# A change to a kernel

A Trainium2 kernel in raw Bass. Each change is traced through the code before it is run; then its result is given, and at the end why.

## The inputs

From the reference program:

~~~python
kernel_name = 'mk_xattn_ffn_d1_seqx_r8_8ed88a'
~~~

The reference program's inputs, by name, type and shape:

~~~text
x: float32 [8, 56, 128]
ctx_1024: float32 [8, 1500, 128]
L0_xattn_Wq: float32 [128, 1024]
L0_xattn_Wkv: float32 [128, 2048]
L0_xattn_Wo: float32 [1024, 128]
L0_xattn_g_in: float32 [128]
L0_xattn_g_out: float32 [128]
L0_xattn_null_kv: float32 [2, 64]
L0_ffn_w_gate: float32 [512, 128]
L0_ffn_w_up: float32 [512, 128]
L0_ffn_w_down: float32 [128, 512]
~~~

## The kernel

This version passes the check below. Parts that the changes do not touch are left out, as marked.

~~~python
from contextlib import ExitStack
import concourse.bass as bass
from concourse import mybir
ALU = mybir.AluOpType
ACT = mybir.ActivationFunctionType
AX = mybir.AxisListType
F32 = mybir.dt.float32
F32R = mybir.dt.float32r
BF16 = mybir.dt.bfloat16
P = 128
B, N, D = 8, 56, 128
M = 1500
H, DH = 16, 64
INNER = H * DH
FF = 512
PAIRS = H // 2
QT = P // H
TILES = N // QT
ROWS = TILES * P
CH, CR = 12, 125
BANK, BANKS = 500, 3
CB = CH // BANKS
NB = 2
GROUPS = B // NB
GR = NB * N
SLOTS = NB * TILES
# ... lines 27 to 30 left out
ROUND = 1.5 * 2.0 ** 23
SCALE = DH ** -0.5
START = [("copy", "wqT0", ("probsT", 0)), ("copy", "wqT1", ("probsT", 1)),
         ("copy", "wkT0", ("probsT", 2)), ("copy", "wkT1", ("probsT", 0)),
         ("copy", "wf0", ("probsT", 1)), ("copy", "wf1", ("probsT", 2)),
         ("copy", "wf2", ("probsT", 0)), ("copy", "wf3", ("probsT", 1)),
         ("split", "ct0", ("scores", 0)), ("split", "ct1", ("scores", 1)), ("split", "ct2", ("scores", 2)),
         ("read", "xT", ("attn", 0)), ("read", "wnk", ("side", 0)),
         ("split", "qk0", ("scores", 0)), ("read", "n0", ("attn", 0)),
         ("split", "qk1", ("scores", 1)), ("read", "n1", ("side", 0)),
# ... lines 41 to 45 left out
FOLD = [(8, 0, "qk0"), (8, 1, "qk1"), (9, 0, "qk2"), (9, 1, "qk3")]
FINISH = [(6, 1, "u0"), (7, 0, "u1"), (7, 1, "o"), (10, 1, "xt"), (11, 0, "gate"), (11, 1, "up"),
          (13, 0, "ht"), (13, 1, "down")]
WEIGHTS = [(3, 1, "wsum"), (5, 0, "wgT"), (6, 0, "wuT"), (7, 0, "wdT"), (7, 1, "nvoT"), (10, 1, "nvo")]
# ... lines 50 to 55 stand in the diff
def steps_at(kind, u, place):
    steps = WEIGHTS if kind == "first" else FINISH
    if kind == "last":
        steps = steps + [x for x in PREP if x[0] < TILES]
    else:
        steps = steps + FOLD + (PREP_FIRST if kind == "first" else PREP)
    return [n for s, p, n in steps if (s, p) == (u, place)]
def steps_of(kind):
    return [n for u in range(SLOTS) for place in (0, 1) for n in steps_at(kind, u, place)]
N_FIRST, N_MIDDLE = len(steps_of("first")), len(steps_of("middle"))
N_SPLIT = len(PREP) + len(FOLD)
class Sides:
    def __init__(self, kind, g):
        self.n = self.split = 0
        self.base = 0 if kind == "first" else N_FIRST + N_MIDDLE * (g - 1)
        self.split_base = N_SPLIT * g
        if kind == "end":
# ... lines 73 to 77 left out
def part_columns(kind, j, second):
    at = P * (TA_LAST if kind == "last" and j == NB - 1 else TA)
    return (at, ROWS) if second else (0, at)
def last_bank_at(v):
    return 2 * (v % AHEAD)
def wait(eng, semaphore, value):
    if isinstance(value, int) and value <= 0:
        return
    eng.wait_ge(semaphore, value)
# ... lines 87 to 90 left out
def build(nc, x, ctx, Wq, Wkv, Wo, g_in, g_out, null_kv, w_gate, w_up, w_down,
          identity, query_of, half_of, head_window, head_of, out):
    with ExitStack() as stack:
# ... lines 94 to 97 left out
        def sem(name):
            return stack.enter_context(nc.semaphore(name))
        scores = psum("scores", [P, BANKS, 512])
        probsT = psum("probsT", [P, CH, P])
# ... lines 102 to 107 stand in the diff
        ctxT_hi = sb("ctxT_hi", [P, 2, M], F32R)
        ctxT_lo = sb("ctxT_lo", [P, 2, M], F32R)
        qk_hi = sb("qk_hi", [P, 2, ROWS], F32R)
        qk_lo = sb("qk_lo", [P, 2, ROWS], F32R)
        qk_next = sb("qk_next", [P, ROWS])
        probs = sb("probs", [P, 2, M + 4])
        pT_hi = sb("pT_hi", [P, CH, ROWS], F32R)
        pT_lo = sb("pT_lo", [P, CH, ROWS], F32R)
        attnT = sb("attnT", [P, NB * ROWS])
        null_probs = sb("null_probs", [P, GROUPS * SLOTS])
        null_sel = sb("null_sel", [P, SLOTS, QT])
# ... lines 119 to 124 left out
        ff_q = sb("ff_q", [P, FF], BF16)
        work = sb("work", [P, 9 * D])
        uT = work[:, 0:PAIRS * GR].rearrange("p (h n) -> p h n", h=PAIRS)
        x2 = work[:, 0:D]
        hqT = work[:, D:3 * D].bitcast(BF16).rearrange("p (k n) -> p k n", n=P)
        yq = work[:, 3 * D:3 * D + D // 2].bitcast(BF16)
        yqT = work[:, 3 * D + D // 2:4 * D].bitcast(BF16)
        hidden = work[0:GR, 4 * D:8 * D]
        z = work[:, 8 * D:9 * D]
        ident = sb("ident", [P, P])
# ... lines 135 to 161 left out
        rstd = sb("rstd", [P, GROUPS])
# ... lines 163 to 170 left out
        wmean = sb("wmean", [P, 3])
# ... lines 172 to 190 left out
        side_filled = sem("side_filled")
        side_drained = sem("side_drained")
        side_rounded = sem("side_rounded")
        side_tanh = sem("side_tanh")
# ... lines 195 to 198 left out
        maxima_found = sem("maxima_found")
        neg_max_ready = sem("neg_max_ready")
        exp_done = sem("exp_done")
# ... lines 202 to 207 stand in the diff
        pT_hi_ready = sem("pT_hi_ready")
        pT_lo_ready = sem("pT_lo_ready")
        attn_ready = sem("attn_ready")
        attn_drained = sem("attn_drained")
# ... lines 212 to 218 left out
        rounding_asked = sem("rounding_asked")
        pool_step = sem("pool_step")
        scales_ready = sem("scales_ready")
        null_sel_ready = sem("null_sel_ready")
        rows_quantised = sem("rows_quantised")
# ... lines 224 to 237 left out
        def _(sp):
            sp.dma_start(xin[0:GR, :, :], x_rows.rearrange("(g p) d -> p g d", p=GR)).then_inc(x_loaded, 16)
            sp.dma_start(ident[:], identity).then_inc(ident_loaded, 16)
            sp.dma_start(wq, Wq).then_inc(wq_loaded, 16)
            sp.dma_start(wk, Wkv[:, 0:INNER]).then_inc(wk_loaded, 16)
            sp.dma_start(raw[0:CR, :, :], ctx_v[0]).then_inc(ctx_loaded, 16)
# ... lines 244 to 250 left out
            def load(batch, transposed, count):
# ... lines 252 to 255 left out
                sp.dma_start(raw[0:CR, :, :], src).then_inc(ctx_loaded, 16)
            def store(group, kind):
                down = Sides(kind, group + 1).base + \
                    (steps_of(kind).index("down") if kind != "end" else len(FINISH) - 1)
                sp.wait_ge(side_drained, down + 1)
# ... lines 261 to 291 left out
        def _(pool):
# ... lines 293 to 296 left out
            def split_low(batch, par):
                pool.wait_ge(ctx_split, 2 * batch + 1)
                pool.tensor_tensor(ctx_lo[0:CR, par, :, :], raw[0:CR, :, :], ctx_hi[0:CR, par, :, :].bitcast(F32),
                                   ALU.subtract).then_inc(ctx_split, 1)
# ... lines 301 to 304 left out
            def normalise(g, u):
                s, par = SLOTS * g + u, u % 2
# ... lines 307 to 309 left out
                pool.tensor_tensor(null_out, probs[:, par, M:M + 1], inv, ALU.mult).then_inc(probs_ready, 1)
                pool.tensor_scalar(probs[:, par, 0:M], probs[:, par, 0:M], inv, 1.0, ALU.mult, ALU.mult
                                   ).then_inc(probs_ready, 1)
# ... lines 313 to 338 left out
            def round_weights(k):
                w = raw_ffn[:, k * FF:(k + 1) * FF]
                pool.wait_ge(scales_found, 1)
                pool.tensor_scalar(w, w, wscale[:, k:k + 1], ROUND, ALU.mult, ALU.add).then_inc(weights_step, 1)
                pool.wait_ge(weights_step, k + 1)
                pool.tensor_scalar(w, w, -ROUND, 1.0, ALU.add, ALU.mult).then_inc(weights_rounded, 1)
            def round_rows(grp):
                pool.wait_ge(rounding_asked, 2 * grp + 1)
                carry()
                pool.tensor_scalar(z[0:GR, :], z[0:GR, :], rstd[0:GR, 0:1], f[0:GR, 3:4], ALU.mult, ALU.mult
                                   ).then_inc(pool_step, 1)
                pool.wait_ge(pool_step, POOL_OPS * grp + 1)
                carry()
                pool.tensor_scalar(z[0:GR, :], z[0:GR, :], ROUND, 1.0, ALU.add, ALU.mult).then_inc(pool_step, 1)
                pool.wait_ge(pool_step, POOL_OPS * grp + 2)
                carry()
                pool.tensor_scalar(yq[0:GR, :], z[0:GR, :], -ROUND, 1.0, ALU.add, ALU.mult
                                   ).then_inc(rows_quantised, 1)
            def scales(grp):
                pool.tensor_scalar(f[0:GR, 4:5], wmean[0:GR, 0:1], f[0:GR, 7:8], 0.5, ALU.mult, ALU.mult
                                   ).then_inc(pool_step, 1)
                pool.wait_ge(pool_step, POOL_OPS * grp + 3)
                carry()
                pool.tensor_scalar(f[0:GR, 5:6], wmean[0:GR, 1:2], f[0:GR, 7:8], f[0:GR, 4:5],
                                   ALU.mult, ALU.mult).then_inc(scales_ready, 1)
            def round_hidden(grp):
                pool.wait_ge(rounding_asked, 2 * grp + 2)
                carry()
                pool.tensor_scalar(hidden, hidden, f[0:GR, 3:4], ROUND, ALU.mult, ALU.add).then_inc(pool_step, 1)
                pool.wait_ge(pool_step, POOL_OPS * grp + 4)
                carry()
                pool.tensor_scalar(ff_q[0:GR, :], hidden, -ROUND, 1.0, ALU.add, ALU.mult
                                   ).then_inc(rows_quantised, 1)
# ... lines 372 to 377 left out
            group("first", 0)
            with pool.Fori(1, GROUPS - 1) as g:
                group("middle", g)
# ... lines 381 to 389 stand in the diff
                s = SLOTS * g + u - 2
                v, b = (u - 2) % TILES, NB * g + (u - 2) // TILES
                act.wait_ge(probsT_ready, s + 1)
# ... lines 393 to 398 stand in the diff
                nc.scalar.copy(pT_hi[0:CR, LATE_C:CH, TA * P:(TA + 1) * P], probsT[0:CR, LATE_C:CH, :]
                               ).then_inc(late_hi_ready, 1)
            def exps(g, u):
                s, par = SLOTS * g + u, u % 2
                act.wait_ge(neg_max_ready, s + 1)
                for k in range(BANKS):
                    n, at = (BANK + 1, last_bank_at(u % TILES)) if k == BANKS - 1 else (BANK, 0)
                    nc.scalar.activation(probs[:, par, k * BANK:k * BANK + n], scores[:, k, at:at + n], ACT.Exp,
                                         bias=neg_max[:, par:par + 1],
                                         accum_out=part_sum[:, par, k:k + 1]).then_inc(exp_done, 1)
            def round_qk(k, bank, rounded):
                e, h = k // 2, HEADS * (k % 2)
# ... lines 411 to 418 stand in the diff
                if name in ("ct0", "ct1", "ct2"):
                    k = int(name[2])
                    nc.scalar.copy(ctxT_hi[:, par, k * BANK:(k + 1) * BANK], side[:, 0:BANK]
                                   ).then_inc(side_rounded, 1)
                elif name[0:2] == "qk":
                    if name == "qk0":
                        act.wait_ge(qk_split, 2 * g + 2)
# ... lines 426 to 432 stand in the diff
                elif name == "gate":
                    act.wait_ge(scales_ready, g)
                    nc.scalar.activation(hidden, side[0:GR, :], ACT.Tanh, scale=f[0:GR, 4:5]).then_inc(side_tanh, 1)
                elif name == "ht":
                    nc.scalar.copy(hqT[:, :, 0:GR], side16[:, 0:FF].rearrange("p (k n) -> p k n", n=P)[:, :, 0:GR]
                                   ).then_inc(side_drained, 1)
                elif name in ("wgT", "wuT", "wdT"):
                    dst = {"wgT": ff_gate, "wuT": ff_up, "wdT": ff_down}[name]
                    nc.scalar.copy(dst[:], side16[:, 0:FF]).then_inc(side_drained, 1)
# ... lines 442 to 446 left out
            def drain_attn(kind, g, u):
                j, v = divmod(u, TILES)
                b = NB * g + j - 1
                second = v == 5
                act.wait_ge(attn_ready, 2 * b + 1 + second)
                base = ROWS * ((j + 1) % 2)
                lo, hi = part_columns(kind if u >= SLOTS else "", (j + 1) % 2, second)
                nc.scalar.copy(attnT[:, base + lo:base + hi], attn[:, 0:hi - lo]).then_inc(attn_drained, 1)
            def group(kind, g):
                sides = Sides(kind, g)
# ... lines 457 to 476 left out
            for n, (lane, name, bank) in enumerate(START):
# ... lines 478 to 481 left out
                if name[0:2] in ("wq", "wk"):
                    dst = wqT if name[1] == "q" else wkT
                    nc.scalar.copy(dst[:, 4 * k:4 * k + 4, :].rearrange("p h d -> p (h d)"), bank_of(bank)
                                   ).then_inc(start_copied, 1)
                elif name[0:2] == "wf":
                    if k == 0:
                        act.wait_ge(ctx_loaded, 16)
                        nc.scalar.copy(ctx_hi[0:CR, 0, :, :], raw[0:CR, :, :]).then_inc(ctx_split, 1)
                    nc.scalar.activation(fold[:, 4 * k:4 * k + 4, :].rearrange("p h d -> p (h d)"), bank_of(bank),
                                         ACT.Copy, scale=SCALE).then_inc(start_copied, 1)
                elif name[0:2] == "ct":
                    nc.scalar.copy(ctxT_hi[:, 0, k * BANK:(k + 1) * BANK], bank_of(bank)[:, 0:BANK]
                                   ).then_inc(start_rounded, 1)
                else:
                    round_qk(k, bank_of(bank), start_rounded)
            group("first", 0)
# ... lines 498 to 510 stand in the diff
                s, par = SLOTS * g + u, u % 2
                dve.wait_ge(scores_ready, 2 * s + 1)
                dve.tensor_reduce(part_max[:, par, 0:1], scores[:, 0:2, 0:BANK], AX.XY, ALU.max
                                  ).then_inc(maxima_found, 1)
            def max_last(g, u):
                s, par = SLOTS * g + u, u % 2
                dve.wait_ge(scores_ready, 2 * s + 2)
                at = last_bank_at(u % TILES)
                dve.tensor_reduce(part_max[:, par, 1:2], scores[:, 2, at:at + BANK + 1], AX.X, ALU.max
                                  ).then_inc(maxima_found, 1)
                dve.wait_ge(maxima_found, 2 * s + 2)
                dve.tensor_reduce(neg_max[:, par:par + 1], part_max[:, par, :], AX.X, ALU.max, negate=True
                                  ).then_inc(neg_max_ready, 1)
            def invert_sums(g, u):
                s, par = SLOTS * g + u, u % 2
                dve.wait_ge(exp_done, BANKS * (s + 1))
                dve.tensor_reduce(row_sum[:, par:par + 1], part_sum[:, par, :], AX.X, ALU.add).then_inc(sum_found, 1)
                dve.wait_ge(sum_found, s + 1)
                dve.reciprocal(inv_sum[:, par:par + 1], row_sum[:, par:par + 1]).then_inc(inv_ready, 1)
            def low_part(g, u):
                s, v = SLOTS * g + u - 2, (u - 2) % TILES
                dve.wait_ge(pT_hi_ready, s + 1)
                c = LATE_C if v == TA else CH
# ... lines 534 to 539 stand in the diff
                dve.tensor_tensor(pT_lo[0:CR, LATE_C:CH, cols], probsT[0:CR, LATE_C:CH, :],
                                  pT_hi[0:CR, LATE_C:CH, cols].bitcast(F32), ALU.subtract).then_inc(late_lo_ready, 1)
            def split_high(batch, par):
                dve.wait_ge(ctx_loaded, 16 * (batch + 1))
                wait(dve, attn_ready, 2 * (batch - 1))
                dve.tensor_copy(ctx_hi[0:CR, par, :, :], raw[0:CR, :, :]).then_inc(ctx_split, 1)
            fin = [0, 0]
            def step(ins):
                fin[1] += 1
                ins.then_inc(finish_step, 1)
            def chain(ins):
                step(ins)
                dve.wait_ge(finish_step, FINISH_OPS * fin[0] + fin[1])
            def moments(src):
                chain(dve.bn_stats(stats[0:GR, 0, :], src))
                dve.memset(f[0:GR, 15:16], 0.0)
                chain(dve.bn_aggr(f[0:GR, 0:2], stats[0:GR, 0, :]))
                dve.tensor_scalar(ve[0:GR, 0:1], f[0:GR, 1:2], EPS, None, ALU.add).then_inc(root_asked, 1)
            def stable_norm(n):
# ... lines 559 to 561 left out
                dve.tensor_scalar(z[0:GR, :], o, f[0:GR, 3:4], None, ALU.mult).then_inc(side_drained, 1)
            def norm_moments(n):
                dve.wait_ge(side_drained, n + 1)
                moments(z[0:GR, :])
            def residual(grp):
                chain(dve.scalar_tensor_tensor(z[0:GR, :], z[0:GR, :], f[0:GR, 0:1], gout[0:GR, :],
                                               ALU.subtract, ALU.mult))
                dve.wait_ge(root_done, 2 + 2 * grp + 1)
                chain(dve.scalar_tensor_tensor(x2[0:GR, :], z[0:GR, :], rstd[0:GR, 0:1], row(xin, grp),
                                               ALU.mult, ALU.add))
                moments(x2[0:GR, :])
            def centre():
                chain(dve.tensor_scalar(z[0:GR, :], x2[0:GR, :], f[0:GR, 0:1], None, ALU.subtract))
                chain(dve.tensor_reduce(f[0:GR, 2:3], z[0:GR, :], AX.X, ALU.max, apply_absolute_value=True))
            def quantise_rows(grp):
                dve.wait_ge(root_done, 2 + 2 * grp + 2)
                chain(dve.tensor_scalar(f[0:GR, 6:7], f[0:GR, 2:3], rstd[0:GR, 0:1], EPS, ALU.mult, ALU.max))
                chain(dve.tensor_scalar(f[0:GR, 7:8], f[0:GR, 6:7], 1.0 / 127.0, None, ALU.mult))
                dve.reciprocal(f[0:GR, 3:4], f[0:GR, 7:8]).then_inc(rounding_asked, 1)
            def hidden_size():
                chain(dve.tensor_reduce(f[0:GR, 2:3], hidden, AX.X, ALU.max, apply_absolute_value=True))
            def quantise_hidden():
# ... lines 584 to 589 stand in the diff
                elif u == 9:
                    centre()
                elif u == 12:
                    quantise_hidden()
# ... lines 594 to 600 left out
            def low_ctxT(k, par, bank, drained):
                cols = slice(k * BANK, (k + 1) * BANK)
                dve.tensor_tensor(ctxT_lo[:, par, cols], bank[:, 0:BANK], ctxT_hi[:, par, cols].bitcast(F32),
                                  ALU.subtract).then_inc(drained, 1)
            def low_qk(k, bank, drained):
                e, h = k // 2, HEADS * (k % 2)
                src = bank[:, 0:HEADS * GR].rearrange("p (h j t i) -> p h j t i", h=HEADS, j=NB, i=QT)
                dve.tensor_tensor(by_head(qk_lo[:, 0, :], e)[:, h:h + HEADS], src[:, :, 0],
                                  by_head(qk_hi[:, 0, :], e)[:, h:h + HEADS].bitcast(F32), ALU.subtract
                                  ).then_inc(drained, 1)
# ... lines 611 to 618 stand in the diff
                    if name[0] == "c":
                        low_ctxT(int(name[2]), par, side, side_drained)
                    else:
                        dve.wait_ge(qk_stashed, 4 * (g + 1) + int(name[2]) + 1)
                        low_qk(int(name[2]), side, side_drained)
                elif name == "wsum":
                    dve.wait_ge(side_filled, n + 1)
                    dve.tensor_scalar(wmean[:], side[:, 0:3], 1.0 / (FF * D), EPS, ALU.mult, ALU.max
                                      ).then_inc(side_drained, 1)
                    dve.wait_ge(side_drained, n + 1)
                    dve.reciprocal(wscale[:], wmean[:]).then_inc(scales_found, 1)
                elif name in ("nvoT", "nvo"):
                    dve.wait_ge(side_filled, n + 1)
                    dve.tensor_copy(nvo[:], side[:, 0:D]).then_inc(side_drained, 1)
                elif name == "u0":
                    dve.wait_ge(probs_ready, 2 * SLOTS * g)
                    cols = null_probs[:, SLOTS * grp:SLOTS * g] if isinstance(grp, int) else \
                        null_probs[:, bass.ds(grp * SLOTS, SLOTS)]
                    dve.tensor_tensor(null_sel[:], cols.unsqueeze(2).broadcast_to((P, SLOTS, QT)),
                                      sel[:].unsqueeze(1).broadcast_to((P, SLOTS, QT)), ALU.mult
                                      ).then_inc(null_sel_ready, 1)
                elif name == "o":
                    fin[0], fin[1] = grp, 0
                    dve.wait_ge(side_filled, n + 1)
                    stable_norm(n)
                elif name == "gate":
                    dve.wait_ge(side_tanh, grp + 1)
                    dve.scalar_tensor_tensor(hidden, hidden, 1.0, side[0:GR, :], ALU.add, ALU.mult
# ... lines 647 to 653 stand in the diff
                    dve.wait_ge(side_filled, n + 1)
                    wait(dve, out_written, 16 * grp)
                    dve.wait_ge(finish_step, FINISH_OPS * grp + fin[1])
                    dve.scalar_tensor_tensor(result[0:GR, :], side[0:GR, 0:D], f[0:GR, 8:9], x2[0:GR, :],
                                             ALU.mult, ALU.add).then_inc(side_drained, 1)
            def clip_weights(k):
                dve.wait_ge(weights_rounded, k + 1)
                if k > 0:
                    dve.wait_ge(side_filled, steps_of("first").index(("wgT", "wuT")[k - 1]) + 1)
                dve.tensor_scalar(ff_q[:], raw_ffn[:, k * FF:(k + 1) * FF], 1.0, -1.0, ALU.min, ALU.max
                                  ).then_inc(weights_quantised, 1)
            def group(kind, g):
                sides = Sides(kind, g)
                o_step = sides.base + (steps_of(kind).index("o") if kind != "first" else 0)
                for u in range(SLOTS):
                    j, v = divmod(u, TILES)
# ... lines 670 to 675 left out
                    if "up" in steps_at(kind, u, 1):
                        side_step("up", sides, g, (j + 1) % 2)
                    if kind != "first" or u >= 2:
                        low_part(g, u)
                    for name in steps_at(kind, u, 1):
                        if name in SPLIT:
                            side_step(name, sides, g, (j + 1) % 2)
# ... lines 683 to 687 left out
                    if v == TILES - 1 and not (kind == "last" and j == NB - 1):
                        split_high(NB * g + j + 1, (j + 1) % 2)
                    for name in steps_at(kind, u, 1):
                        if name not in SPLIT and name != "up":
                            side_step(name, sides, g, (j + 1) % 2)
                    if kind != "first":
# ... lines 694 to 699 stand in the diff
                    steps[0] += 1
                    ins.then_inc(start_step, 1)
                dve.wait_ge(start_step, steps[0])
            def start_moments(src):
                start_chain([dve.bn_stats(stats[0:GR, k, :], src[0:GR, k, :]) for k in range(GROUPS)])
                start_chain([dve.bn_aggr(mv[0:GR, k, :], stats[0:GR, k, :]) for k in range(GROUPS)])
                dve.tensor_scalar(ve[0:GR, :], mv[0:GR, :, 1], EPS, None, ALU.add).then_inc(root_asked, 1)
# ... lines 707 to 709 left out
            start_chain([dve.tensor_scalar(xw[:, k, :], xin[0:GR, k, :], mv[0:GR, k, 0:1], rstd[0:GR, k:k + 1],
                                           ALU.subtract, ALU.mult) for k in range(GROUPS)])
            start_chain([dve.tensor_reduce(mxs[0:GR, :], xw, AX.X, ALU.max)])
            start_chain([dve.reciprocal(ve[0:GR, :], mxs[0:GR, :])])
            start_chain([dve.tensor_scalar(xw[:, k, :], xw[:, k, :], ve[0:GR, k:k + 1], None, ALU.mult)
# ... lines 715 to 717 left out
            dve.tensor_copy(ident16[:], ident[:]).then_inc(xn_ready, 1)
            dve.wait_ge(small_loaded, SMALL)
            dve.tensor_scalar(halves[:], halves[:], null_k[:, 0:1], None, ALU.mult).then_inc(xn_ready, 1)
            dve.wait_ge(root_done, 2)
            for k in range(GROUPS):
                dve.tensor_scalar(xw[:, k, :], xw[:, k, :], mv[0:GR, k, 0:1], rstd[0:GR, k:k + 1],
                                  ALU.subtract, ALU.mult).then_inc(xn_ready, 1)
            names = [name for _, name, _ in START]
            for n in map(names.index, VECTOR_ORDER):
                lane, name, bank = START[n]
# ... lines 728 to 730 left out
                if name == "wnk":
                    dve.tensor_scalar(wnk, src[:, 0:H], SCALE, None, ALU.mult).then_inc(start_read, 1)
# ... lines 733 to 737 left out
                elif name == "n1":
                    slots = GROUPS * SLOTS
                    dve.tensor_tensor(null_rows, src[:, 0:GROUPS * GR].rearrange("p (s i) -> p s i", i=QT),
                                      sel[:].unsqueeze(1).broadcast_to((P, slots, QT)), ALU.mult
                                      ).then_inc(start_read, 1)
                    dve.wait_ge(start_read, 4)
                    dve.tensor_reduce(null_scores[:], null_rows, AX.X, ALU.add).then_inc(start_read, 1)
# ... lines 745 to 750 left out
                        dve.wait_ge(qk_stashed, k + 1)
                        low_qk(k, src, start_split)
            group("first", 0)
# ... lines 754 to 761 stand in the diff
                    norm_moments(sides.base + sides.n - 1)
# ... lines 763 to 773 stand in the diff
                nc.tensor.matmul(out_ap, high, m_high, start=start, stop=False)
                nc.tensor.matmul(out_ap, high, m_low, start=False, stop=False)
                return nc.tensor.matmul(out_ap, low, m_high, start=False, stop=stop)
            def score_banks(g, u, banks, prepared_at):
                j, v = divmod(u, TILES)
                s, par = SLOTS * g + u, j % 2
                if v == 0:
                    wait(pe, side_drained, prepared_at - (j == 0 and 0 in banks))
                    if j == 1 and 0 in banks:
                        pe.wait_ge(qk_split, 2 * g + 2)
                cols = slice(v * P, (v + 1) * P)
                for k in banks:
                    wait(pe, exp_done, BANKS * (s - 1) + k + 1)
                    keys = slice(k * BANK, (k + 1) * BANK)
                    at = last_bank_at(v) if k == BANKS - 1 else 0
                    if k == BANKS - 1 and at == 0:
                        n = min(AHEAD, TILES - v)
                        nc.tensor.matmul(scores[:, k, BANK:BANK + 2 * n - 1:2], ident[:],
# ... lines 792 to 796 left out
            def transpose_probs(g, u):
                s, par = SLOTS * g + u - 2, u % 2
                j, v = divmod(u, TILES)
                pe.wait_ge(probs_ready, 2 * (s + 1))
                wait(pe, pT_lo_ready, s)
                for c in range(CH):
                    if c == LATE_C and v == TA + 3:
                        pe.wait_ge(late_lo_ready, NB * g + j + 1)
                    last = nc.tensor.transpose(probsT[0:CR, c, :], probs[:, par, c * CR:(c + 1) * CR], ident[:])
                last.then_inc(probsT_ready, 1)
            def probs_by_ctx(kind, g, u):
                j, v = divmod(u, TILES)
                if v == TILES - 1:
                    b, jb, first, part, parts = NB * g + j, j, True, 0, 3
                elif v < 2:
                    b, jb, first, part, parts = NB * g + j - 1, j - 1, True, v + 1, 3
                else:
                    b, jb, first, part, parts = NB * g + j - 1, j - 1, False, v - 2, 4
                par = jb % 2
                lo, hi = part_columns(kind if u >= SLOTS - 1 else "", jb % 2, not first)
                tiles = hi // P
                if part == 0:
                    pe.wait_ge(pT_lo_ready, SLOTS * g + TILES * (j - (not first)) + tiles)
                    wait(pe, attn_drained, 2 * b + (not first))
                    pe.wait_ge(ctx_split, 2 * (b + 1))
                per = CH // parts
                for c in range(part * per, (part + 1) * per):
                    pairs = ((ctx_hi, pT_hi), (ctx_lo, pT_hi), (ctx_hi, pT_lo))
                    for i, (w, m) in enumerate(pairs):
                        last = nc.tensor.matmul(attn[:, 0:hi - lo], w[0:CR, par, c, :], m[0:CR, c, lo:hi],
# ... lines 827 to 832 stand in the diff
                                               ident[0:CR, 0:CR])
                return last
            def fold_queries(k, rows, bank):
# ... lines 836 to 844 stand in the diff
                elif name[0:2] == "qk":
                    at = GR * (g + 1)
                    last = fold_queries(int(name[2]), xnT[:, at:at + GR] if isinstance(at, int) else
                                        xnT[:, bass.ds(at, GR)], side)
                elif name in ("u0", "u1"):
                    k = int(name[1])
                    if k == 0:
                        pe.wait_ge(attn_drained, 2 * NB * g)
# ... lines 853 to 859 stand in the diff
                    pe.wait_ge(null_sel_ready, g)
                    nc.tensor.matmul(side[0:GR, 0:D], null_sel[:].rearrange("p s i -> p (s i)"), nvo[:],
                                     start=True, stop=False)
                    for h in range(PAIRS):
                        last = nc.tensor.matmul(side[0:GR, 0:D], uT[:, h, :], wo[:, h, :],
                                                start=False, stop=(h == PAIRS - 1))
                elif name == "xt":
                    pe.wait_ge(rows_quantised, 2 * g - 1)
# ... lines 868 to 874 stand in the diff
                        last = nc.tensor.transpose(side16[:, k * P:k * P + GR], ff_q[0:GR, k * P:(k + 1) * P],
                                                   ident16[0:GR, 0:GR])
                elif name == "down":
                    for k in range(FF // P):
                        last = nc.tensor.matmul(side[0:GR, 0:D], hqT[:, k, 0:GR], ff_down[:, k * P:(k + 1) * P],
                                                start=(k == 0), stop=(k == FF // P - 1))
                elif name == "wsum":
                    pe.wait_ge(weights_summed, 3)
                    last = nc.tensor.matmul(side[:, 0:3], ones[:], wabs[:], start=True, stop=True)
                elif name in ("wgT", "wuT", "wdT"):
                    pe.wait_ge(weights_quantised, 1 + ("wgT", "wuT", "wdT").index(name))
                    for k in range(FF // P):
                        last = nc.tensor.transpose(side16[:, k * P:(k + 1) * P], ff_q[:, k * P:(k + 1) * P],
                                                   ident16[:])
                elif name == "nvoT":
                    pe.wait_ge(window_set, 1)
                    for h in range(PAIRS):
                        last = nc.tensor.matmul(side[:, 0:P], wo[:, h, :],
# ... lines 893 to 897 left out
            def group(kind, g):
                sides = Sides(kind, g)
# ... lines 900 to 918 left out
            for n, (lane, name, bank) in enumerate(START):
                done, banks = {"copy": (start_copied, 3), "read": (start_read, 2), "split": (start_split, 3)}[lane]
                wait(pe, done, lanes[lane] - banks + 1)
# ... lines 922 to 948 left out
                elif name == "xT":
                    pe.wait_ge(xn_ready, 2 + GROUPS)
                    for i in range(GROUPS):
                        last = nc.tensor.transpose(out_bank[:, i * GR:(i + 1) * GR], xw[:, i, :],
                                                   ident[0:GR, 0:GR])
# ... lines 954 to 965 left out
            pe.wait_ge(start_split, 7)
            pe.wait_ge(start_read, 5)
            group("first", 0)
# ... lines 969 to 981 stand in the diff
    import numpy as _np
    import concourse.bacc as _bacc
    from concourse import mybir as _mybir
# ... lines 985 to 989 left out
    arrays["query_of"] = (((r % DH) // PAIRS)[:, None] == _np.arange(QT)[None, :]).astype(_np.float32)
    window = _np.zeros((P, 2, QT, 15), _np.float32)
    window[0:DH, 0, :, PAIRS - 1] = 1.0
    window[DH:P, 1, :, PAIRS - 1] = 1.0
    arrays["half_of"] = (r[:, None] // DH == _np.arange(2)[None, :]).astype(_np.float32)
    arrays["head_window"] = window.reshape(P, 16, 15)
    arrays["head_of"] = (_np.arange(H)[:, None] == (2 * (r % PAIRS) + r // DH)[None, :]).astype(_np.float32)
# ... lines 997 to 1002 left out
~~~

## The check

Each version is built for the chip and then run in the instruction-level simulator with its race detector on. The run must end, and the outputs must be finite and agree with the reference within bounds. A version can fail by a data race, a semaphore race, a deadlock, NaN or inf, wrong values, a read of memory that it has not written, or a refusal by the build. The simulator fills memory that was never written with NaN and refuses most reads of bytes that still belong to an earlier tile.

## Change 1, to the kernel above

~~~diff
--- before.py
+++ after.py
@@ -50,6 +50,7 @@
 PREP_FIRST = [(0, 1, "ct0"), (1, 0, "ct1"), (1, 1, "ct2")] + PREP[3:]
 SPLIT = ("qk0", "qk1", "qk2", "qk3", "ct0", "ct1", "ct2")
 EARLY = ("ct0", "ct1", "ct2", "qk0", "qk1", "qk2", "qk3", "xt")
+APART = ("u1", "up")
 HEADS = 4
 POOL_OPS = 4
 FINISH_OPS = 15
@@ -102,6 +103,8 @@
         attn = psum("attn", [P, 512])
         side = psum("side", [P, 512])
         side16 = side[:].bitcast(BF16)
+        def side_bank(kind, name):
+            return probsT[:, 0:4, :].rearrange("p c n -> p (c n)") if kind == "end" and name in APART else side[:]
         raw = sb("raw", [P, CH, D])
         ctx_hi = sb("ctx_hi", [P, 2, CH, D], F32R)
         ctx_lo = sb("ctx_lo", [P, 2, CH, D], F32R)
@@ -202,6 +205,9 @@
         sum_found = sem("sum_found")
         inv_ready = sem("inv_ready")
         probs_ready = sem("probs_ready")
+        end_transposed = sem("end_transposed")
+        end_hi_ready = sem("end_hi_ready")
+        end_lo_ready = sem("end_lo_ready")
         late_hi_ready = sem("late_hi_ready")
         late_lo_ready = sem("late_lo_ready")
         probsT_ready = sem("probsT_ready")
@@ -381,9 +387,6 @@
             group("last", GROUPS - 1)
             root(1, 2 + 2 * (GROUPS - 1) + 1)
             root(1, 2 + 2 * (GROUPS - 1) + 2)
-            round_rows(GROUPS - 1)
-            scales(GROUPS - 1)
-            round_hidden(GROUPS - 1)
         @block.scalar
         def _(act):
             def high_part(g, u):
@@ -393,6 +396,12 @@
                 wait(act, attn_ready, 2 * (b - 1) + (1 if v <= TA else 2))
                 c = LATE_C if v == TA else CH
                 nc.scalar.copy(pT_hi[0:CR, 0:c, v * P:(v + 1) * P], probsT[0:CR, 0:c, :]).then_inc(pT_hi_ready, 1)
+            def end_high(i):
+                cols = slice((TILES - 2 + i) * P, (TILES - 1 + i) * P)
+                for k in range(BANKS):
+                    act.wait_ge(end_transposed, BANKS * i + k + 1)
+                    c = slice(k * CB, (k + 1) * CB)
+                    nc.scalar.copy(pT_hi[0:CR, c, cols], probsT[0:CR, c, :]).then_inc(end_hi_ready, 1)
             def late_high(g, u):
                 b = NB * g + (u - 2) // TILES
                 wait(act, attn_ready, 2 * (b - 1) + 2)
@@ -411,8 +420,9 @@
                 src = bank[:, 0:HEADS * GR].rearrange("p (h j t i) -> p h j t i", h=HEADS, j=NB, i=QT)
                 nc.scalar.copy(by_head(qk_next[:], e)[:, h:h + HEADS], src[:, :, 1]).then_inc(qk_stashed, 1)
                 nc.scalar.copy(by_head(qk_hi[:, 0, :], e)[:, h:h + HEADS], src[:, :, 0]).then_inc(rounded, 1)
-            def side_step(name, sides, g, par):
+            def side_step(name, sides, g, par, kind=""):
                 n, r = sides.take(name)
+                bank = side_bank(kind, name)
                 if name in ("o", "wsum", "nvoT", "nvo", "up", "down"):
                     return
                 act.wait_ge(side_filled, n + 1)
@@ -426,7 +436,7 @@
                     round_qk(int(name[2]), side, side_rounded)
                 elif name in ("u0", "u1"):
                     k = int(name[1])
-                    nc.scalar.copy(uT[:, 4 * k:4 * k + 4, :], side[:, 0:4 * GR].rearrange("p (h n) -> p h n", h=4)
+                    nc.scalar.copy(uT[:, 4 * k:4 * k + 4, :], bank[:, 0:4 * GR].rearrange("p (h n) -> p h n", h=4)
                                    ).then_inc(side_drained, 1)
                 elif name == "xt":
                     nc.scalar.copy(yqT[:, 0:GR], side16[:, 0:GR]).then_inc(side_drained, 1)
@@ -498,13 +508,14 @@
             with act.Fori(1, GROUPS - 1) as g:
                 group("middle", g)
             group("last", GROUPS - 1)
-            for u in (SLOTS, SLOTS + 1):
-                high_part(GROUPS - 1, u)
+            act.wait_ge(attn_ready, 2 * (B - 1))
+            for i in range(2):
+                end_high(i)
             drain_attn("last", GROUPS - 1, SLOTS + 1)
             drain_attn("last", GROUPS - 1, SLOTS + 5)
             sides = Sides("end", GROUPS)
             for _, _, name in FINISH:
-                side_step(name, sides, GROUPS, 0)
+                side_step(name, sides, GROUPS, 0, "end")
         @block.vector
         def _(dve):
             def max_banks(g, u):
@@ -534,6 +545,13 @@
                 cols = slice(v * P, (v + 1) * P)
                 dve.tensor_tensor(pT_lo[0:CR, 0:c, cols], probsT[0:CR, 0:c, :], pT_hi[0:CR, 0:c, cols].bitcast(F32),
                                   ALU.subtract).then_inc(pT_lo_ready, 1)
+            def end_low(i):
+                cols = slice((TILES - 2 + i) * P, (TILES - 1 + i) * P)
+                for k in range(BANKS):
+                    dve.wait_ge(end_hi_ready, BANKS * i + k + 1)
+                    c = slice(k * CB, (k + 1) * CB)
+                    dve.tensor_tensor(pT_lo[0:CR, c, cols], probsT[0:CR, c, :], pT_hi[0:CR, c, cols].bitcast(F32),
+                                      ALU.subtract).then_inc(end_lo_ready, 1)
             def late_low(g, u):
                 dve.wait_ge(late_hi_ready, NB * g + (u - 2) // TILES + 1)
                 cols = slice(TA * P, (TA + 1) * P)
@@ -584,6 +602,18 @@
                 chain(dve.tensor_scalar(f[0:GR, 7:8], f[0:GR, 2:3], EPS, 1.0 / 127.0, ALU.max, ALU.mult))
                 dve.reciprocal(f[0:GR, 3:4], f[0:GR, 7:8]).then_inc(rounding_asked, 1)
                 step(dve.tensor_scalar(f[0:GR, 8:9], wmean[0:GR, 2:3], f[0:GR, 7:8], None, ALU.mult))
+            def end_round_rows():
+                dve.wait_ge(rounding_asked, 2 * GROUPS - 1)
+                chain(dve.tensor_scalar(z[0:GR, :], z[0:GR, :], rstd[0:GR, 0:1], f[0:GR, 3:4], ALU.mult, ALU.mult))
+                chain(dve.tensor_scalar(z[0:GR, :], z[0:GR, :], ROUND, None, ALU.add))
+                dve.tensor_scalar(yq[0:GR, :], z[0:GR, :], ROUND, None, ALU.subtract).then_inc(rows_quantised, 1)
+                chain(dve.tensor_scalar(f[0:GR, 4:5], wmean[0:GR, 0:1], f[0:GR, 7:8], 0.5, ALU.mult, ALU.mult))
+                dve.tensor_scalar(f[0:GR, 5:6], wmean[0:GR, 1:2], f[0:GR, 7:8], f[0:GR, 4:5],
+                                  ALU.mult, ALU.mult).then_inc(scales_ready, 1)
+            def end_round_hidden():
+                dve.wait_ge(rounding_asked, 2 * GROUPS)
+                chain(dve.tensor_scalar(hidden, hidden, f[0:GR, 3:4], ROUND, ALU.mult, ALU.add))
+                dve.tensor_scalar(ff_q[0:GR, :], hidden, ROUND, None, ALU.subtract).then_inc(rows_quantised, 1)
             def finish_between(u, grp, o_step):
                 if u == 8:
                     norm_moments(o_step)
@@ -611,8 +641,9 @@
             def split_high_qk(g):
                 dve.wait_ge(qk_stashed, 4 * (g + 1))
                 dve.tensor_copy(qk_hi[:, 1, :], qk_next[:]).then_inc(qk_split, 1)
-            def side_step(name, sides, g, par):
+            def side_step(name, sides, g, par, kind=""):
                 n, r = sides.take(name)
+                bank = side_bank(kind, name)
                 grp = g - 1
                 if name in SPLIT:
                     dve.wait_ge(side_rounded, r + 1)
@@ -647,7 +678,9 @@
                                              ).then_inc(side_drained, 1)
                 elif name == "up":
                     dve.wait_ge(side_filled, n + 1)
-                    dve.scalar_tensor_tensor(hidden, hidden, f[0:GR, 5:6], side[0:GR, :], ALU.mult, ALU.mult
+                    if kind == "end":
+                        dve.wait_ge(side_drained, n)
+                    dve.scalar_tensor_tensor(hidden, hidden, f[0:GR, 5:6], bank[0:GR, :], ALU.mult, ALU.mult
                                              ).then_inc(side_drained, 1)
                     dve.wait_ge(side_drained, n + 1)
                 elif name == "down":
@@ -694,6 +727,7 @@
                         finish_after(u, g - 1)
                     elif u in (4, 5, 6):
                         clip_weights(u - 4)
+                assert kind == "first" or fin[1] == FINISH_OPS, fin[1]
             steps = [0]
             def start_chain(instructions):
                 for ins in instructions:
@@ -754,8 +788,8 @@
             with dve.Fori(1, GROUPS - 1) as g:
                 group("middle", g)
             group("last", GROUPS - 1)
-            for u in (SLOTS, SLOTS + 1):
-                low_part(GROUPS - 1, u)
+            for i in range(2):
+                end_low(i)
             sides = Sides("end", GROUPS)
             for _, _, name in FINISH:
                 if name == "xt":
@@ -763,11 +797,12 @@
                     residual(GROUPS - 1)
                     centre()
                     quantise_rows(GROUPS - 1)
+                    end_round_rows()
                 if name == "ht":
                     hidden_size()
                     quantise_hidden()
-                side_step(name, sides, GROUPS, 0)
-            assert fin[1] == FINISH_OPS, fin[1]
+                    end_round_hidden()
+                side_step(name, sides, GROUPS, 0, "end")
         @block.tensor
         def _(pe):
             def three_passes(out_ap, high, low, m_high, m_low, start, stop):
@@ -827,6 +862,31 @@
                                                 start=(c == 0 and i == 0), stop=(c == CH - 1 and i == 2))
                 if part == parts - 1:
                     last.then_inc(attn_ready, 1)
+            def end_transposes(i):
+                s = GROUPS * SLOTS - 2 + i
+                pe.wait_ge(probs_ready, 2 * (s + 1))
+                if i == 0:
+                    pe.wait_ge(pT_lo_ready, s)
+                for c in range(CH):
+                    if i > 0 and c % CB == 0:
+                        pe.wait_ge(end_lo_ready, c // CB + 1)
+                    last = nc.tensor.transpose(probsT[0:CR, c, :], probs[:, s % 2, c * CR:(c + 1) * CR], ident[:])
+                    if c % CB == CB - 1:
+                        last.then_inc(end_transposed, 1)
+            def end_probs_by_ctx():
+                lo, hi = part_columns("last", NB - 1, True)
+                par = (B - 1) % 2
+                pe.wait_ge(attn_drained, 2 * B - 1)
+                pe.wait_ge(end_hi_ready, 2 * BANKS)
+                for c in range(CH):
+                    for w in (ctx_hi, ctx_lo):
+                        nc.tensor.matmul(attn[:, 0:hi - lo], w[0:CR, par, c, :], pT_hi[0:CR, c, lo:hi],
+                                         start=(c == 0 and w is ctx_hi), stop=False)
+                pe.wait_ge(end_lo_ready, 2 * BANKS)
+                for c in range(CH):
+                    last = nc.tensor.matmul(attn[:, 0:hi - lo], ctx_hi[0:CR, par, c, :], pT_lo[0:CR, c, lo:hi],
+                                            start=False, stop=(c == CH - 1))
+                last.then_inc(attn_ready, 1)
             def transpose_ctx(k, bank):
                 for i in range(CB):
                     last = nc.tensor.transpose(bank[:, i * CR:(i + 1) * CR], raw[0:CR, CB * k + i, :],
@@ -836,9 +896,11 @@
                 for i in range(HEADS):
                     last = nc.tensor.matmul(bank[:, i * GR:(i + 1) * GR], fold[:, HEADS * k + i, :], rows, start=True, stop=True)
                 return last
-            def side_step(name, sides, g, j):
+            def side_step(name, sides, g, j, kind=""):
                 n, _ = sides.take(name)
-                wait(pe, side_drained, n)
+                bank = side_bank(kind, name)
+                if kind != "end" or name not in APART:
+                    wait(pe, side_drained, n)
                 if name in ("ct0", "ct1", "ct2"):
                     pe.wait_ge(ctx_loaded, 16 * (NB * g + j + 2))
                     last = transpose_ctx(int(name[2]), side)
@@ -853,7 +915,7 @@
                     for h in range(4 * k, 4 * k + 4):
                         for e in range(2):
                             last = nc.tensor.matmul(
-                                side[e * DH:(e + 1) * DH, (h % 4) * GR:(h % 4 + 1) * GR],
+                                bank[e * DH:(e + 1) * DH, (h % 4) * GR:(h % 4 + 1) * GR],
                                 wv[:, h * P + e * DH:h * P + (e + 1) * DH], attn_by_head[:, :, e, :, h],
                                 start=True, stop=True)
                 elif name == "o":
@@ -868,7 +930,7 @@
                     last = nc.tensor.transpose(side16[:, 0:GR], yq[0:GR, :], ident16[0:GR, 0:GR])
                 elif name in ("gate", "up"):
                     w = ff_gate if name == "gate" else ff_up
-                    last = nc.tensor.matmul(side[0:GR, :], yqT[:, 0:GR], w[:], start=True, stop=True)
+                    last = nc.tensor.matmul(bank[0:GR, :], yqT[:, 0:GR], w[:], start=True, stop=True)
                 elif name == "ht":
                     pe.wait_ge(rows_quantised, 2 * g)
                     for k in range(FF // P):
@@ -969,13 +1031,13 @@
             with pe.Fori(1, GROUPS - 1) as g:
                 group("middle", g)
             group("last", GROUPS - 1)
-            for u in range(SLOTS, SLOTS + TILES - 1):
-                if u < SLOTS + 2:
-                    transpose_probs(GROUPS - 1, u)
-                probs_by_ctx("last", GROUPS - 1, u)
+            for i in range(2):
+                end_transposes(i)
+                probs_by_ctx("last", GROUPS - 1, SLOTS + i)
+            end_probs_by_ctx()
             sides = Sides("end", GROUPS)
             for _, _, name in FINISH:
-                side_step(name, sides, GROUPS, 0)
+                side_step(name, sides, GROUPS, 0, "end")
 _INS = ["x", "ctx_1024", "L0_xattn_Wq", "L0_xattn_Wkv", "L0_xattn_Wo", "L0_xattn_g_in", "L0_xattn_g_out",
         "L0_xattn_null_kv", "L0_ffn_w_gate", "L0_ffn_w_up", "L0_ffn_w_down"]
 def kernel(**inputs):
~~~

### Trace

1. Hunks in order.
 - `APART = ("u1", "up")`; `side_bank` gives those two steps `probsT[:, 0:4, :]` when kind is "end".
 - New semaphores `end_transposed`, `end_hi_ready`, `end_lo_ready`.
 - Pool loses `round_rows`, `scales`, `round_hidden` for group 3.
 - ACT: `end_high` replaces `high_part` for u = 14, 15, one `attn_ready` wait ahead of it; `side_step` uses `bank` for u0/u1.
 - DVE: `end_low`, `end_round_rows`, `end_round_hidden`; "up" uses `bank` and an added `side_drained` wait; the count assert moves into `group`.
 - PE: `end_transposes`, `end_probs_by_ctx`; u1 and "up" drop `wait(pe, side_drained, n)` at the end.

2. Numbers. TILES = 56/8 = 7, ROWS = 896, CB = 4, GROUPS = 4, GR = 112, SLOTS = 14. `probsT` is 12·128·4 = 6144 bytes, three banks; four chunks fill one bank exactly. PSUM holds scores 3, probsT 3, attn 1, side 1: eight banks, as before.

3. Transposes, i = 0. s = 4·14 − 2 = 54. `probs_ready` ≥ 110; Pool gives two per slot, so slot 54 is normalised, and `s % 2` = 0 matches its `par`. Is probsT free? `pe.wait_ge(pT_lo_ready, s)` asks 54, which `low_part(3, 13)` gives (its s is 53). DVE's read follows ACT's read by `pT_hi_ready`. Late chunks of the last batch were waited for at v = TA+3. Free.

4. i = 1 is s = 55, `probs_ready` ≥ 112 of 56·2. At c = 0, 4, 8 PE waits `end_lo_ready` ≥ 1, 2, 3, so DVE has left that bank, and DVE followed ACT there through `end_hi_ready`. Within a round ACT reads bank k after `end_transposed` ≥ 3i+k+1, while PE writes bank k+1 and DVE reads an earlier one. The Trainium skill says different banks do not collide, and that matmuls complete in program order, so the increment on a bank's last chunk covers its four transposes.

5. Columns. `end_high` and `end_low` write tiles 5 and 6, columns 640:768 and 768:896. Could PE still be reading them? For batch 6, ACT waits `attn_ready` ≥ 14 (both parts of batches 0 to 6); DVE's pT_lo writes follow by `end_hi_ready`. For batch 7, the first part reads columns 0:P·TA_LAST. TA_LAST is not printed, but part 0 at u = 13 waits `pT_lo_ready` ≥ 49 + TA_LAST, and in the passing order only 54 is reachable there, so TA_LAST ≤ 5. Disjoint.

6. Second part of batch 7. Removed waits: `pT_lo_ready`, `attn_drained`, `ctx_split`. Now `attn_drained` ≥ 15 comes from `drain_attn(..., 15)`; `end_hi_ready` and `end_lo_ready` ≥ 6 cover tiles 5 and 6; any tile from TA_LAST to 4 is covered by `pT_lo_ready` ≥ 54 in step 3; `ctx_split` ≥ 16 was met by part 0 at u = 13. Start is set only at c = 0 with ctx_hi, 36 products in all, stop on the last. `attn_ready` goes 15 after the first part, 16 here; the two drains wait for 15 and 16.

7. Can it lock? ACT: two `end_high`, then the drain for 15. PE: transposes 0, part 1, transposes 1 (needs DVE, which needs ACT on round 0), part 2, `attn_ready` = 15, then `attn_drained` 15. Nothing ACT needs for `end_high(1)` lies behind its own drain. No cycle.

8. u1 in probsT bank 0. Last users were `end_low(1)` and ACT; PE already passed `end_lo_ready` ≥ 6. ACT waits `side_filled` n+1, copies u0 then u1 from `bank`, each with `side_drained`; "o" waits for both. `uT` has no earlier user left, because u0 waited for the previous down to drain, and u1 follows it on both engines.

9. "up" in the same bank. PE passed `side_drained` through u1 at "o", so the bank is free; yqT is covered by the wait at "gate". Early filling only raises `side_filled` for ≥ waits. What of DVE reading `hidden` that its own gate step wrote? The old order went through PE's dropped wait; the new `dve.wait_ge(side_drained, n)` asks for gate's increment. One PSUM operand, 112 × 512 fp32, one bank. The next write of side, by ht, waits `side_drained` through up, hence gate.

10. Rows rounding on DVE. `rounding_asked` ≥ 7 is `quantise_rows` of group 3, whose reciprocal wrote f[3:4]. `rstd` was covered by `root_done` ≥ 10. Both z operations are `chain`, so each read follows a completed write; the DRAIN does not cover that, as the Trainium skill states, and `chain` does. The arithmetic is Pool's: scale, add ROUND stored in fp32, subtract into bf16 yq. f[4:5] is chained before f[5:6]. f[5:6] itself is unchained, but `scales_ready` ≥ 4 lets ACT tanh run, then `side_tanh` ≥ 4 gates DVE before "up" reads it.

11. Do two incrementers clash? Pool gives `rows_quantised` 1 to 6, DVE 7 and 8. PE waited 6 before filling what DVE's down of group 2 reads, so Pool's six precede DVE's. `scales_ready` 3 precedes 4 through ACT and `side_tanh` likewise. The same paths order Pool's old accesses to z, yq, hidden, ff_q and f against DVE's new ones. `pool_step` simply stops at 12, with no later waiter.

12. Hidden rounding. "up" ends with its own drained wait, hidden_size and quantise_hidden follow, then `rounding_asked` ≥ 8 gives f[3:4]. The chained hidden·f3 + ROUND precedes ff_q. PE's ht asks 8.

13. Counts. FINISH_OPS stays 15; the end makes 15 + 3 + 1 = 19 steps. Chains wait on 45 + fin[1], and down on 45 + 19, both the true count, and no group follows. The moved assert sees a full set by slot 13 for middle and last groups, since each later base uses 15 per group.

14. The `carry()` body is not printed; nothing printed shows work depending on the three removed calls.

15. The riskiest access is "up" into probsT without PE's drained wait; its bank is freed by the wait at "o", and hidden by `dve.wait_ge(side_drained, n)`. No fault was found, so a clean run is forecast.

Verdict before the run: it passes the check (chance of passing: 88 in 100).

### Result

The version passed the check.

## Why change 1 passed

A near version failed with a data race:

~~~text
RaceCondition: Single-core race (core 0)
READ(work) without proper synchronization with prior op WRITE(work) which is DVE instruction #548, but this READ is only synchronized with DVE instructions through #547.
Prior Instruction I-2154 : DVE TensorScalarPtr wait:S[side_tanh]>=4 out=[dt.float32@work_set+512:[[1152, 112], [1, 512]]] in=[dt.float32@work_set+512:[[1152, 112], [1, 512]], 1, dt.float32@side_set:[[512, 112], [1, 512]]] op0=AluOpType.add reverse0=False op1=AluOpType.mult reverse1=False apply_transpose=False is_tensor_scalar_addr=False is_scalar_tensor_tensor=True is_tensor_tensor_scan=False negate_second_output=False  update:S[side_drained]++1
[cut]
~~~

From that version to this one:

~~~diff
--- before.py
+++ after.py
@@ -679,4 +679,6 @@
                 elif name == "up":
                     dve.wait_ge(side_filled, n + 1)
+                    if kind == "end":
+                        dve.wait_ge(side_drained, n)
                     dve.scalar_tensor_tensor(hidden, hidden, f[0:GR, 5:6], bank[0:GR, :], ALU.mult, ALU.mult
                                              ).then_inc(side_drained, 1)
~~~

The weakest place is "up" at the end. Its matmul now writes `probsT`, so `if kind != "end" or name not in APART:` skips `wait(pe, side_drained, n)`. Before the change that wait did a second job. PE filled "up" only after DVE's gate step had raised `side_drained`, so DVE's `side_filled` wait also proved the gate write to `hidden` complete. With the skip, `side_filled` can arrive while that write is still in flight.

The added `dve.wait_ge(side_drained, n)` restores the order directly: n counts the earlier side steps, gate's increment included.

The near version lacks exactly that wait. Its message names the prior write: a DVE instruction waiting on `side_tanh` >= 4, updating `side_drained`, in place on `work`, which is gate's write of `hidden`. The reader is cut off, but it is likely the "up" `scalar_tensor_tensor`, the next to read `hidden`.

The deciding rule is in the message, which counts DVE as synchronized only through #547, and in the Trainium skill's VectorE page: DRAIN does not make a same-engine read after write safe. The bank itself is free, because "o" waited for u1's drain and PE had passed `end_lo_ready` 6. The simulator pass settles nothing about the chip; a chip run was not run.

The trace in hindsight. The forecast was right. Step 9 decided it: it asked what orders DVE's read of `hidden` after its own gate write, saw that the old order ran through PE's dropped wait, and closed it with the new `side_drained` wait. The near version's race is on that access. Recounted: 15 + 4 end steps give 19, `rows_quantised` 6 from Pool and 7, 8 from DVE, `pool_step` 12. Steps 3 and 5 leaned on `TA` and `TA_LAST`, and step 14 on the unprinted `carry()`; the clean run shows no fault there for this build.

To carry over. When a change drops a cross-engine wait because a result moved to another PSUM bank, check which same-engine read-after-write orders that wait also carried, here DVE's in-place update of `hidden`, and find the line that replaces each.
